# A change to a kernel

A Trainium2 kernel in raw Bass. Each change is traced through the code before it is run; then its result is given, and at the end why.

## The reference

~~~python
import numpy as np
import jax
import jax.numpy as jnp
def _softmax(x, axis=-1):
    return jax.nn.softmax(x, axis=axis)
def _gelu(x):
    return jax.nn.gelu(x, approximate=True)
def _silu(x):
    return jax.nn.silu(x)
def _sigmoid(x):
    return jax.nn.sigmoid(x)
def _layernorm(x, axis=-1, eps=1e-05):
    m = jnp.mean(x, axis=axis, keepdims=True)
    v = jnp.var(x, axis=axis, keepdims=True)
    return (x - m) / jnp.sqrt(v + eps)
def _scatter_add(tgt, idx, src, axis=0):
    return tgt.at[idx].add(src)
def _segment_sum(src, seg, n):
    return jax.ops.segment_sum(src, seg, n)
kernel_name = 'mk_prb_d1_jaxref_r4_607e33'
def setup_inputs(seed: int=0):
    np.random.seed(seed)
    _w = jnp.asarray
    def _L0_attn_setup():
        import jax, jax.numpy as jnp
        import numpy as np
        EMBED_DIM = 256
        NUM_HEADS = 16
        HEAD_DIM = EMBED_DIM // NUM_HEADS
        SCALING = HEAD_DIM ** (-0.5)
        key = jax.random.key(seed)
        k1, k2, k3, k4, k5 = jax.random.split(key, 5)
        B, S, E, H = (2, 512, EMBED_DIM, NUM_HEADS)
        x = jax.random.normal(k1, (B, S, E), dtype=jnp.float32)
        W_A = jax.random.normal(k2, (H, E), dtype=jnp.float32) * E ** (-0.5)
        W_V = jax.random.normal(k3, (E, E), dtype=jnp.float32) * E ** (-0.5)
        W_O = jax.random.normal(k4, (E, E), dtype=jnp.float32) * E ** (-0.5)
        b_O = jax.random.normal(k5, (E,), dtype=jnp.float32) * 0.01
        return {'x': x, 'W_A': W_A, 'W_V': W_V, 'W_O': W_O, 'b_O': b_O}
    _L0_attn_in = _L0_attn_setup()
    def _L0_ffn_setup():
        import jax, jax.numpy as jnp
        import numpy as np
        B, S, D, E, K = (4, 512, 256, 8, 2)
        H = 4 * D
        key = jax.random.key(seed)
        k0, k1, k2, k3 = jax.random.split(key, 4)
        x = jax.random.normal(k0, (B, S, D), dtype=jnp.float32)
        router_w = jax.random.normal(k1, (E, D), dtype=jnp.float32) * 0.02
        w1 = jax.random.normal(k2, (E, H, D), dtype=jnp.float32) * 0.02
        w2 = jax.random.normal(k3, (E, D, H), dtype=jnp.float32) * 0.02
        return {'x': x, 'router_w': router_w, 'w1': w1, 'w2': w2}
    _L0_ffn_in = _L0_ffn_setup()
    _d = {'L0_attn_x': _L0_attn_in['x'], 'L0_attn_W_A': _L0_attn_in['W_A'], 'L0_attn_W_V': _L0_attn_in['W_V'], 'L0_attn_W_O': _L0_attn_in['W_O'], 'L0_attn_b_O': _L0_attn_in['b_O'], 'L0_ffn_router_w': _L0_ffn_in['router_w'], 'L0_ffn_w1': _L0_ffn_in['w1'], 'L0_ffn_w2': _L0_ffn_in['w2']}
    _x0 = _d['L0_attn_x']
    _d['L0_attn_x'] = jax.random.normal(jax.random.fold_in(jax.random.key(seed), 1), (4, 1024, 256), dtype=_x0.dtype)
    del _x0
    return _d
def reference(L0_attn_x, L0_attn_W_A, L0_attn_W_V, L0_attn_W_O, L0_attn_b_O, L0_ffn_router_w, L0_ffn_w1, L0_ffn_w2):
    def _L0_attn_ref(x, W_A, W_V, W_O, b_O):
        import jax, jax.numpy as jnp
        import numpy as np
        EMBED_DIM = 256
        NUM_HEADS = 16
        HEAD_DIM = EMBED_DIM // NUM_HEADS
        SCALING = HEAD_DIM ** (-0.5)
        B, S, E = x.shape
        H, D = (NUM_HEADS, HEAD_DIM)
        z = jnp.einsum('bse,he->bsh', x, W_A) * SCALING
        z = jax.nn.softmax(z, axis=1)
        zp = jnp.transpose(z, (0, 2, 1))
        i = jnp.arange(S)[:, None]
        j = jnp.arange(S)[None, :]
        idx = (i - j) % S
        tril = (j <= i).astype(x.dtype)
        roll = zp[:, :, idx] * tril
        v = jnp.einsum('bse,fe->bsf', x, W_V).reshape(B, S, H, D)
        out = jnp.einsum('bhij,bjhd->bihd', roll, v).reshape(B, S, E)
        return jnp.einsum('bse,fe->bsf', out, W_O) + b_O
    def _L0_ffn_ref(x, router_w, w1, w2):
        import jax, jax.numpy as jnp
        import numpy as np
        B, S, D, E, K = (4, 512, 256, 8, 2)
        H = 4 * D
        b, s, d = x.shape
        e = router_w.shape[0]
        logits = jnp.einsum('bsd,ed->bse', x, router_w)
        probs = jax.nn.softmax(logits, axis=-1)
        topk_vals, topk_idx = jax.lax.top_k(probs, K)
        x_flat = x.reshape(b * s, d)
        vals = topk_vals.reshape(b * s, K)
        idx = topk_idx.reshape(b * s, K)
        out = jnp.zeros_like(x_flat)
        for eid in range(e):
            w = jnp.sum(jnp.where(idx == eid, vals, jnp.zeros((), x.dtype)), axis=-1)
            h = jax.nn.gelu(x_flat @ w1[eid].T, approximate=False)
            y = h @ w2[eid].T
            out = out + w[:, None] * y
        return out.reshape(b, s, d)
    x = L0_attn_x
    xn = _layernorm(x, axis=-1)
    x = x + _L0_attn_ref(xn, L0_attn_W_A, L0_attn_W_V, L0_attn_W_O, L0_attn_b_O) + _L0_ffn_ref(xn, L0_ffn_router_w, L0_ffn_w1, L0_ffn_w2)
    return x
_drawn_inputs = setup_inputs
def setup_inputs(seed=0):
    import zlib
    import numpy as np
    out = dict(_drawn_inputs(seed))
    spreads = {}
    factors = {'L0_attn_W_A': 2.862, 'L0_attn_b_O': 5.825}
    for name, (base, spread) in spreads.items():
        noise = np.random.default_rng([zlib.crc32(name.encode()), seed]).standard_normal(out[name].shape)
        drawn = base * np.exp(spread * noise) if base else spread * noise
        out[name] = jnp.asarray(drawn.astype(out[name].dtype))
    for name, factor in factors.items():
        out[name] = (out[name] * factor).astype(out[name].dtype)
    return out
~~~

## The kernel

This version passes the check below. Parts that the changes do not touch are left out, as marked.

~~~python
from contextlib import ExitStack
import concourse.bass as bass
from concourse import mybir
F32 = mybir.dt.float32
F16 = mybir.dt.float16
BF16 = mybir.dt.bfloat16
I32 = mybir.dt.int32
U32 = mybir.dt.uint32
ALU = mybir.AluOpType
ACT = mybir.ActivationFunctionType
AX = mybir.AxisListType
P = 128
B, S, D = 4, 1024, 256
NH, HD = 16, 16
NE, H = 8, 1024
TOK = B * S
NT = TOK // P
NJ = S // P
KD = D // P
KH = H // P
NP = 32
TS = 256
NTILE = (2 * TOK) // TS + NE - 1
NCOL = NTILE * TS // P
ROW = D + NE
PADROWS = 2 * P
NZ = S + P
HG = NH // NJ
NU = B * NJ
SH = 6
MAYBE = NU + NJ - SH
PC = 2
PIECE = 1024
NPIECE = NE * 4
PRE = 4
KB = 16
NBLK = 2 * NT // KB
NPAIR = NT // 2
BIG = 1e30
SCALE = float(HD) ** -0.5
EPS = 1e-5
C_ID, C_S, C_PAD, C_KEY, C_E = 0, P, P + NTILE, P + NTILE + NCOL, P + NTILE + NCOL + NE
C_F = C_E + NE
C_UT, C_ONE, C_NI = 0, P, 2 * P
C_B = 3 * P
C_TOK, C_IA, C_IR = 0, 2 * NT, 2 * NT + NCOL * KB
C_H = C_IR + P * KB
def build(nc, x, wlz, wvT, woT, b_o, w1T, w2T, const_f, const_b, const_h, zeros, out):
    x_g = x.rearrange("(b t p) d -> t p b d", p=P, t=NJ)
    x_cp = x.rearrange("(b a r) d -> b a (r d)", a=P, b=B)
    out_b = out[0:TOK, :].rearrange("(b a r) d -> b a (r d)", a=P, b=B)
    out_pair = out[0:TOK, :].rearrange("(g t p) d -> g p t d", p=P, t=2)
    w1_v = w1T.rearrange("e (k p) h -> e k p h", p=P)
    w2_v = w2T.rearrange("e (f c p) d -> e f p c d", p=P, f=2)
    with ExitStack() as ctx:
        xn_dram = nc.dram_tensor("xn_table", [TOK + PADROWS, ROW], F32).ap()
        z_dram = nc.dram_tensor("z_reversed", [B, NJ, HG, 2, NZ], BF16).ap()
        v_dram = nc.dram_tensor("v_halves", [P, 2 * NH * NJ * HD], BF16).ap()
        xn_g = xn_dram[0:TOK, :].rearrange("(b t p) d -> t p b d", p=P, t=NJ)
        xn_w8 = xn_dram[0:TOK, :].rearrange("(b t p) d -> p t b d", p=P, t=NJ)
        cursor = [16512]
        def sb(name, shape, dt, zone=None):
            size = 4 if dt in (F32, I32, U32) else 2
            for n in shape[1:]:
                size *= n
            c = cursor if zone is None else zone
            t = nc.alloc_sbuf_tensor_at(name, shape, dt, offset=c[0])
            c[0] += (size + 31) // 32 * 32
            return t
        w1_at = cursor[0]
        w1s = sb("w1s", [P, NE, 2, KD, H], BF16)
        w2_at = cursor[0]
        w2s = sb("w2s", [P, NE, KH, 2 * D], BF16)
        EXP = 2 * KD * H * 2
        xnT = sb("xnT", [P, NPAIR, 2 * D], F32, [w1_at + 4 * EXP])
        vtmp = sb("v_split3", [P, 2, NH, NJ, HD], BF16, [w1_at + 3 * EXP])
        ch = sb("const_h", [P, C_H], F16, [w1_at + 2 * EXP])
        xw = sb("x_normed", [P, NT, D], F32, [w2_at + 3 * EXP])
        zone = [w2_at + 3 * EXP]
        ohr = sb("onehot_r", [P, 2, P, KB], F16, zone)
        oha = sb("onehot_a", [P, 2, NCOL, KB], F16, zone)
        ohv = sb("onehot_v", [P, 2, NCOL, KB], F16, zone)
        ge = sb("tile_ge", [P, 2, NTILE, NE], F32, zone)
        idf = sb("list_f", [P, 2, NCOL], F32, zone)
        stage = [sb(f"w_stage{i}", [P, PIECE], F32, [w2_at + at * EXP + half * EXP // 2])
# ... lines 86 to 88 left out
        zone = [cursor[0]]
        vs = sb("v_split", [P, 3, 2, NH, NJ, HD], BF16)
        av = sb("attn_conv", [P, 3, 2, NH * HD, NJ // 2], F32, zone)
        assert zone[0] == cursor[0]
        zone = [cursor[0]]
        at = sb("attn_rows", [P, 4, D], F32, zone)
        y = sb("y", [P, 2, D], F32, zone)
        bo = sb("b_o", [P, D], F32, zone)
        xs = sb("x_sorted", [P, 2, 2, ROW], F32, zone)
        wo = sb("w_o", [P, KD, D], F32, zone)
        xT = sb("xT_split", [P, 2, KD, TS], BF16, zone)
        act = sb("gelu", [P, 2, 2 * TS], F32, zone)
        gh = sb("gelu_hi", [P, KH, TS], BF16, zone)
        gl_at = zone[0]
        gl = sb("gelu_lo", [P, KH, TS], BF16, zone)
        main_end = zone[0]
        zone = [cursor[0]]
# ... lines 106 to 109 left out
        t8 = sb("route_t8", [P, NT, NE], F32, zone)
# ... lines 111 to 123 left out
        zone = [gl_at]
# ... lines 125 to 145 left out
        tei = sb("tile_place", [P, NTILE + 1], I32)
        idt = sb("list", [P, NCOL], U32)
        g8 = sb("gate8", [P, 2, NE], F32)
        gate = sb("gate", [P, 2], F32)
        assert cursor[0] <= nc.sbuf_usable_end, (cursor[0], nc.sbuf_usable_end)
        bank = [ctx.enter_context(nc.psum_tensor(f"bank{i}", [P, 512], F32)) for i in range(4)]
        psz = ctx.enter_context(nc.psum_tensor("bank45", [P, 2, 512], F32))
        bank6 = ctx.enter_context(nc.psum_tensor("bank6", [P, 512], F32))
        bank7 = ctx.enter_context(nc.psum_tensor("bank7", [P, 512], F32))
        ps_t = (bank[0], bank[1], bank6, bank7)
        ps_lg = (bank[2], bank[3])
        ps_v = ps_t
        ps_cnt = bank[2][:, 0:2 * NE]
        ps_list = bank[2][:, P:P + NCOL]
        ps_h = [bank[0], bank[1], bank[2], bank[0]]
        ps_c = bank[3][:, 0:HG * P].rearrange("p (i c) -> p i c", c=HG * HD)
        ps_y = [psz[:, 0, 0:D], psz[:, 1, 0:D]]
        ps_x = bank6
        ps_ot, ps_o = bank7[:, 0:D], bank7[:, D:2 * D]
        ident = cf[:, C_ID:C_ID + P]
        def sems(text):
            return [ctx.enter_context(nc.semaphore(n)) for n in text.split()]
        cf_in, cb_in, ch_in, wcat_in, wv_in, wo_in, pads_out, x_out, xn_out, z_out, w8_out = sems(
            "cf_in cb_in ch_in wcat_in wv_in wo_in pads_out x_out xn_out z_out w8_out")
# ... lines 170 to 172 left out
        g_in = sems("g_in0 g_in1")
        v3_moved, acc_out = sems("v3_moved acc_out")
        consts_done, zpad_done, stats_done, aggr_done, std_done, rstd_done, coef_done, xn_done = sems(
            "consts_done zpad_done stats_done aggr_done std_done rstd_done coef_done xn_done")
# ... lines 177 to 179 left out
        ztp_done, zmax_done, zneg_done, zexp_done, zrec_done, zhi_done, zsplit_done = sems(
            "ztp_done zmax_done zneg_done zexp_done zrec_done zhi_done zsplit_done")
        route, rsub_done, route_exp, mask_done, gates_done, cnt_done, order_done = sems(
            "route rsub_done route_exp mask_done gates_done cnt_done order_done")
        cols_done, ohv_done, rows_done, listmm_done, list_done, tiles_done = sems(
            "cols_done ohv_done rows_done listmm_done list_done tiles_done")
        xtp_done, xhi_done, xlo_done, g1_done, gelu_done, glo_done, g2_done, y_done = sems(
            "xtp_done xhi_done xlo_done g1_done gelu_done glo_done g2_done y_done")
        g8_done, gate_done, conv_done, aoevac_done, aotp_done, aoT_done, wo_done, at_done = sems(
            "g8_done gate_done conv_done aoevac_done aotp_done aoT_done wo_done at_done")
        def evac_wait(eng, i):
            if i % 4 == 3:
                eng.wait_ge(evac_dve, i // 4 + 1)
            else:
                eng.wait_ge(evac_act, i - i // 4 + 1)
        def w_piece(place, q):
            if q < 2:
                return w1s[:, place, 0, q], w1s[:, place, 1, q], lambda s: s[:, :]
            half = w2s[:, place, (q - 2) * KH // 2:(q - 1) * KH // 2]
            return half[:, :, 0:D], half[:, :, D:2 * D], lambda s: s[:, :].rearrange("p (c d) -> p c d", d=D)
        def v_place(b):
            return vtmp if b == B - 1 else vs[:, b % (B - 1)]
        def acc_before(n):
            return 2 * n + min(max(n - 2, 0), NU) // 2
        def conv_at(n):
            if n < 4:
                return [PC + 2 * n, PC + 2 * n + 1]
            return [n + SH] if n + SH < NU else []
        def proj_at(n):
            if n < 4:
                return [0, 1] if n == 3 else []
            return [n - 2] if n - 2 < NU else []
        def for_tiles(eng, run):
            def units(n):
                run(n, [divmod(u, NJ) for u in conv_at(n)], [divmod(u, NJ) for u in proj_at(n)])
            for n in range(MAYBE):
                units(n)
            eng.wait_ge(tiles_done, 1)
            used = eng.value_load(tei[0:1, NTILE:NTILE + 1], min_val=2 * TOK // TS, max_val=NTILE)
            for n in range(MAYBE, NTILE):
                with eng.If(used > n):
                    units(n)
        block = ctx.enter_context(nc.Block())
        @block.sync
        def _(sp):
            def x_load(g):
                sp.dma_start(xw[:, B * g:B * (g + 1), :], x_g[g]).then_inc(x_in[g], 16)
            x_load(0)
            sp.dma_start(cf[:, :], const_f).then_inc(cf_in, 16)
            x_load(1)
            sp.dma_start(wcat[:, :, :], wlz.rearrange("(k p) n -> p k n", p=P)).then_inc(wcat_in, 16)
            for g in range(2, NJ):
                x_load(g)
            sp.dma_start(wv[:, :, :], wvT.rearrange("(k p) n -> p k n", p=P)).then_inc(wv_in, 16)
            sp.dma_start(cb[:, :], const_b).then_inc(cb_in, 16)
            sp.dma_start(ch[:, :], const_h).then_inc(ch_in, 16)
            for g in range(NJ):
                sp.wait_ge(xn_done, B * (g + 1))
                sp.dma_start(xn_g[g, :, :, 0:D], xw[:, B * g:B * (g + 1), :]).then_inc(xn_out, 16)
            sp.dma_start(xn_dram[TOK:TOK + PADROWS, :], zeros).then_inc(pads_out, 16)
            sp.dma_start(out[TOK:TOK + PADROWS, :], zeros[:, 0:D]).then_inc(pads_out, 16)
            sp.wait_ge(gates_done, 1)
            for j in range(NJ):
                sp.dma_start(xn_w8[:, j, :, D:ROW], t8[:, B * j:B * (j + 1), :]).then_inc(w8_out, 16)
            def load_piece(c):
                e = sp.value_load(e8i[0:1, 2, c // 4:c // 4 + 1], min_val=0, max_val=NE - 1)
                if c > PRE:
                    sp.wait_ge(wlo_done, c)
                _hi, _lo, view = w_piece(c // 4, c % 4)
                src = w1_v[e, c % 4] if c % 4 < 2 else w2_v[e, c % 4 - 2]
                sp.dma_start(view(stage[min(c, PRE)]), src).then_inc(stage_in[min(c, PRE)], 16)
            def toeplitz(u):
                src = z_dram[u // NJ, u % NJ]
                src = bass.AP(src.tensor, src.offset, [[1, P], [NZ, HG * 2], [1, S]])
                sp.dma_start(tz[:, u % 2].rearrange("p h l s -> p (h l) s"), src).then_inc(T_in[u % 2], 16)
            sp.wait_ge(order_done, 1)
            for c in range(PRE):
                load_piece(c)
            sp.wait_ge(zsplit_done, 1)
            for b in range(B):
                sp.dma_start(z_dram[b].rearrange("u h l s -> (u h) l s"), zhl[NP * b:NP * b + NH, :, :]
                             ).then_inc(z_out, 16)
            sp.wait_ge(z_out, 16 * B)
            for u in range(2):
                toeplitz(u)
            load_piece(PRE)
            sp.wait_ge(list_done, 1)
            sp.dma_start(wo[:, :, :], woT.rearrange("(k p) n -> p k n", p=P)).then_inc(wo_in, 16)
            sp.dma_start(bo[:, :], b_o.partition_broadcast(P)).then_inc(wo_in, 16)
            sp.wait_ge(vlo_done, NPAIR)
            sp.dma_start(v_dram[:, :], vtmp[:, :, :, :, :].rearrange("p l h j d -> p (l h j d)")
                         ).then_inc(v3_moved, 16)
            def reload(u):
                if u + 2 < NU:
                    sp.wait_ge(conv_done, u + 1)
                    toeplitz(u + 2)
            for u in range(PC):
                reload(u)
            for n in range(MAYBE):
                if 0 < n and n + PRE < NPIECE:
                    load_piece(n + PRE)
                for u in conv_at(n):
                    reload(u)
                if n == NJ + 1:
                    sp.wait_ge(aotp_done, NJ)
                    sp.wait_ge(v3_moved, 16)
                    sp.dma_start(vs[:, 0].rearrange("p l h j d -> p (l h j d)"),
                                 v_dram[:, :]).then_inc(v3_moved, 16)
        @block.gpsimd
        def _(pool):
            nc.gpsimd.memset(zhl[:, :, S:NZ], 0.0).then_inc(zpad_done, 1)
            for q in range(B):
                pool.wait_ge(x_in[2 * q + 1], 16)
                nc.gpsimd.dma_start(out_b[q], x_cp[q]).then_inc(x_out, 16)
            def gather(n):
                for m in range(2):
                    nc.gpsimd.indirect_dma_start(
                        out=xs[:, n % 2, m, :], out_offset=None, in_=xn_dram[:, :],
                        in_offset=bass.IndirectOffsetOnAxis(ap=idt[:, 2 * n + m:2 * n + m + 1], axis=0),
                    ).then_inc(g_in[n % 2], 16)
            def tile(n, convs, projs):
                ahead = acc_before(n)
                if n + 2 < NTILE:
                    pool.wait_ge(gate_done, n + 1)
                    pool.wait_ge(xtp_done, n + 1)
                    gather(n + 2)
                if projs and projs[-1][1] % 2 == 1:
                    add_rows(*projs[-1], ahead)
                    ahead = ahead + 1
                for m in range(2):
                    pool.wait_ge(y_done, 2 * n + m + 1)
                    if n == 0:
                        pool.wait_ge(x_out, 16 * B)
                    if m == 0 and n > 0:
                        pool.wait_ge(acc_out, 16 * ahead)
                    nc.gpsimd.indirect_dma_start(
                        out=out[:, :], out_offset=bass.IndirectOffsetOnAxis(
                            ap=idt[:, 2 * n + m:2 * n + m + 1], axis=0),
                        in_=y[:, m, :], in_offset=None, compute_op=ALU.add,
                    ).then_inc(acc_out, 16)
                if n >= MAYBE - 1:
                    pool.wait_ge(acc_out, 16 * acc_before(n + 1))
            def add_rows(b, j, ahead):
                pool.wait_ge(at_done, NJ * b + j + 1)
                pool.wait_ge(acc_out, 16 * ahead)
                k = (j - 1) % 4
                nc.gpsimd.dma_start(out_pair[(NJ // 2) * b + j // 2], at[:, k:k + 2, :],
                                    accum_op=ALU.add).then_inc(acc_out, 16)
            pool.wait_ge(xn_out, 16 * NJ)
            pool.wait_ge(w8_out, 16 * NJ)
            pool.wait_ge(pads_out, 32)
            pool.wait_ge(z_out, 16 * B)
            pool.wait_ge(list_done, 1)
            gather(0)
            gather(1)
            for_tiles(pool, tile)
        @block.scalar
        def _(a):
            def std_of(g):
                a.wait_ge(aggr_done, B * (g + 1))
                nc.scalar.activation(std[:, B * g:B * (g + 1)], mv[:, B * g:B * (g + 1), 1], ACT.Sqrt,
                                     bias=eps[:, :]).then_inc(std_done, 1)
            def norm(t):
                if t % B == 0:
                    a.wait_ge(coef_done, t // B + 1)
                nc.scalar.activation(xw[:, t, :], xw[:, t, :], ACT.Identity, bias=nmr[:, t:t + 1],
                                     scale=rstd[:, t:t + 1]).then_inc(xn_done, 1)
            def turned_in(i):
                if i % 4 == 3:
                    return
                a.wait_ge(tp_done, i + 1)
                nc.scalar.activation(xnT[:, i, :], ps_t[i % 4][:, :], ACT.Copy).then_inc(evac_act, 1)
            def v_hi(i):
                a.wait_ge(vmm_done, i + 1)
                b, j = i // 4, 2 * (i % 4)
                nc.scalar.activation(v_place(b)[:, 0, :, j:j + 2, :].rearrange("p h j d -> p j h d"),
                                     ps_v[i % 4].rearrange("p (j h d) -> p j h d", j=2, h=NH),
                                     ACT.Copy).then_inc(vhi_done, 1)
            def v_lo(i):
                a.wait_ge(vneg_done, i + 1)
                b, j = i // 4, 2 * (i % 4)
                nc.scalar.activation(v_place(b)[:, 1, :, j:j + 2, :].rearrange("p h j d -> p j h d"),
                                     ps_v[i % 4].rearrange("p (j h d) -> p j h d", j=2, h=NH),
                                     ACT.Copy).then_inc(vlo_done, 1)
            def split_hi(n, place, q):
                hi, _lo, view = w_piece(place, q)
                if n < 0:
                    a.wait_ge(stage_in[n + PRE], 16)
                    s = stage[n + PRE]
                else:
                    a.wait_ge(stage_in[PRE], 16 * (n + 1))
                    s = stage[PRE]
                nc.scalar.activation(hi, view(s), ACT.Copy).then_inc(whi_done, 1)
            def evacuate(u, b, j):
                a.wait_ge(conv_done, u + 1)
                dst = av[:, b % (B - 1), :, HG * HD * j:HG * HD * (j + 1), :].rearrange("p f c i -> p f i c")
                nc.scalar.activation(dst, ps_c.rearrange("p (f i) c -> p f i c", f=2),
                                     ACT.Copy).then_inc(aoevac_done, 1)
# ... lines 378 to 380 left out
            for g in range(NJ):
                for t in range(B * g, B * (g + 1)):
                    norm(t)
                if g + 1 < NJ:
                    std_of(g + 1)
                if g >= 1:
                    turned_in(2 * g - 2)
                    turned_in(2 * g - 1)
                if g == 6:
                    a.wait_ge(lg_done, NT // 2)
                    nc.scalar.activation(lgz[:, 0:NT // 2, :].rearrange("p t n -> p (t n)"), ps_lg[0][:, :],
                                         ACT.Copy).then_inc(lgA_done, 1)
            turned_in(NPAIR - 2)
            turned_in(NPAIR - 1)
            for i in range(NPAIR):
# ... lines 396 to 410 left out
                                         scale=zst[:, 3:4]).then_inc(zhi_done, 1)
                if i >= NPAIR - PRE:
                    c = i - (NPAIR - PRE)
                    split_hi(c - PRE, 0, c)
            v_lo(NPAIR - 1)
            nc.scalar.activation(warm[:, :], eps[:, :], ACT.Gelu)
            def x_hi(n):
                a.wait_ge(xtp_done, n + 1)
                nc.scalar.activation(xT[:, 0].rearrange("p k n -> p (k n)"), ps_x[:, :],
                                     ACT.Copy).then_inc(xhi_done, 1)
            def turned(b, j):
                a.wait_ge(aotp_done, NJ * b + j + 1)
                nc.scalar.activation(aoT[:, :, ::-1], ps_ot.rearrange("p (k n) -> p k n", k=KD),
                                     ACT.Copy).then_inc(aoT_done, 1)
            def tile(n, convs, projs):
                for q in range(4):
                    a.wait_ge(g1_done, 4 * n + q + 1)
                    if n > 0 or q >= 2:
                        a.wait_ge(glo_done, 4 * n + q - 1)
                    nc.scalar.activation(act[:, q % 2, :], ps_h[q][:, :], ACT.Gelu)
                    nc.scalar.activation(gh[:, 2 * q:2 * q + 2, :].rearrange("p c n -> p (c n)"), ps_h[q][:, :],
                                         ACT.Gelu).then_inc(gelu_done, 1)
                if len(convs) == 2:
                    evacuate(NJ * convs[0][0] + convs[0][1], *convs[0])
                if n + 1 < NTILE:
                    x_hi(n + 1)
                if projs:
                    turned(*projs[0])
                if convs:
                    evacuate(NJ * convs[-1][0] + convs[-1][1], *convs[-1])
                if len(projs) == 2:
                    turned(*projs[1])
                if n + PRE < NPIECE:
                    split_hi(n, *divmod(n + PRE, 4))
            x_hi(0)
            for u in range(PC):
                evacuate(u, 0, u)
            a.wait_ge(xn_out, 16 * NJ)
            for_tiles(a, tile)
        @block.tensor
        def _(pe):
            def turn(i):
                pe.wait_ge(xn_done, 2 * i + 2)
                if i >= 4:
                    evac_wait(pe, i - 4)
# ... lines 456 to 481 left out
            def minus_hi(i):
                b, j = i // 4, 2 * (i % 4)
                pe.wait_ge(vhi_done, i + 1)
                nc.tensor.matmul(ps_v[i % 4].rearrange("p (j h d) -> p j h d", j=2, h=NH), cb[:, C_NI:C_NI + P],
                                 v_place(b)[:, 0, :, j:j + 2, :].rearrange("p h j d -> p j h d"),
                                 start=False, stop=True, skip_group_check=True).then_inc(vneg_done, 1)
# ... lines 488 to 532 left out
            def convolve(u, b, j):
                pe.wait_ge(T_in[j % 2], 16 * (NJ // 2 * b + j // 2) + 16)
                if b == B - 1 and j == 0:
                    pe.wait_ge(v3_moved, 32)
                if u > 0:
                    pe.wait_ge(aoevac_done, u)
                for h in range(HG):
                    for k in range(NJ):
                        for tl, vl in ((0, 0), (0, 1), (1, 0)):
                            v = vs[:, b % (B - 1), vl, HG * j + h, 0:NJ - k, :]
                            ins = nc.tensor.matmul(ps_c[:, k:NJ, h * HD:(h + 1) * HD],
                                                   tz[:, j % 2, h, tl, (NJ - 1 - k) * P:(NJ - k) * P],
                                                   v,
                                                   start=(k == 0 and tl + vl == 0),
                                                   stop=(k == NJ - 1 and tl == 1), skip_group_check=True)
                ins.then_inc(conv_done, 1)
            def x_turn(n):
                pe.wait_ge(g_in[n % 2], 32 * (n // 2) + 32)
                if n > 0:
                    pe.wait_ge(xlo_done, n)
                for k in range(KD):
                    for m in range(2):
                        ins = nc.tensor.transpose(ps_x[:, k * TS + m * P:k * TS + (m + 1) * P],
                                                  xs[:, n % 2, m, k * P:(k + 1) * P], ident)
                ins.then_inc(xtp_done, 1)
            def turn_out(b, j):
                if j == 0:
                    pe.wait_ge(aoevac_done, NJ * b + NJ)
                if b + j > 0:
                    pe.wait_ge(at_done, NJ * b + j)
                for c in range(KD):
                    ins = nc.tensor.transpose(ps_ot[:, c * P:(c + 1) * P],
                                              av[:, b % (B - 1), j // 4, c * P:(c + 1) * P, j % 4], ident)
                ins.then_inc(aotp_done, 1)
            def project_out(b, j):
                pe.wait_ge(aoT_done, NJ * b + j + 1)
                for c in range(KD):
                    ins = nc.tensor.matmul(ps_o, aoT[:, c, :], wo[:, c, :], start=(c == 0), stop=(c == KD - 1))
                ins.then_inc(wo_done, 1)
            def tile(n, convs, projs):
                e = pe.value_load(tei[0:1, n:n + 1], min_val=0, max_val=NE - 1)
                pe.wait_ge(xlo_done, n + 1)
                split = 4 * (n // 4)
                if n < NPIECE:
                    pe.wait_ge(wlo_done, split + 2)
                for q in range(4):
                    if q == 3:
                        pe.wait_ge(gelu_done, 4 * n + 1)
                    elif n > 0:
                        pe.wait_ge(gelu_done, 4 * n if q == 0 else 4 * n + q - 3)
                    for c in (2 * q, 2 * q + 1):
                        o = ps_h[q][:, (c % 2) * TS:(c % 2 + 1) * TS]
                        for k in range(KD):
                            for wl, xl in ((0, 0), (0, 1), (1, 0)):
                                ins = nc.tensor.matmul(o, w1s[:, e, wl, k, c * P:(c + 1) * P], xT[:, xl, k, :],
                                                       start=(k == 0 and wl + xl == 0),
                                                       stop=(k == KD - 1 and wl == 1))
                    ins.then_inc(g1_done, 1)
                if len(convs) == 2:
                    convolve(NJ * convs[0][0] + convs[0][1], *convs[0])
                if n + 1 < NTILE:
                    x_turn(n + 1)
                if n == 3:
                    pe.wait_ge(wo_in, 32)
                if projs:
                    turn_out(*projs[0])
                if convs:
                    convolve(NJ * convs[-1][0] + convs[-1][1], *convs[-1])
                if projs and convs:
                    project_out(*projs[0])
                if len(projs) == 2:
                    turn_out(*projs[1])
                if n < NPIECE:
                    pe.wait_ge(wlo_done, split + 4)
                for m in range(2):
                    if n > 0:
                        pe.wait_ge(y_done, 2 * n + m - 1)
                    for c in range(KH):
                        if m == 0 and c % 2 == 0:
                            pe.wait_ge(glo_done, 4 * n + c // 2 + 1)
                        hi, lo = gh[:, c, m * P:(m + 1) * P], gl[:, c, m * P:(m + 1) * P]
                        nc.tensor.matmul(ps_y[m], hi, w2s[:, e, c, D:2 * D], start=(c == 0), stop=False)
                        nc.tensor.matmul(ps_y[m], hi, w2s[:, e, c, 0:D], start=False, stop=False)
                        ins = nc.tensor.matmul(ps_y[m], lo, w2s[:, e, c, 0:D], start=False, stop=(c == KH - 1))
                    ins.then_inc(g2_done, 1)
                    if m == 0 and projs and (len(projs) == 2 or not convs):
                        project_out(*projs[-1])
            convolve(0, 0, 0)
            pe.wait_ge(vlo_done, NPAIR)
            x_turn(0)
            convolve(1, 0, 1)
            pe.wait_ge(tiles_done, 1)
            for_tiles(pe, tile)
        @block.vector
        def _(v):
            nc.vector.memset(eps[:, :], EPS).then_inc(consts_done, 1)
# ... lines 629 to 632 left out
            def stats(t):
                if t % B == 0:
                    v.wait_ge(x_in[t // B], 16)
                nc.vector.bn_stats(st[:, t % NJ, :], xw[:, t, :]).then_inc(stats_done, 1)
            def aggr(t):
                v.wait_ge(stats_done, t + 1)
                nc.vector.bn_aggr(mv[:, t, :], st[:, t % NJ, :]).then_inc(aggr_done, 1)
            def coefs(g):
                lo, hi = B * g, B * (g + 1)
                v.wait_ge(std_done, g + 1)
                nc.vector.reciprocal(rstd[:, lo:hi], std[:, lo:hi]).then_inc(rstd_done, 1)
                v.wait_ge(rstd_done, g + 1)
                nc.vector.scalar_tensor_tensor(nmr[:, lo:hi], mv[:, lo:hi, 0], -1.0, rstd[:, lo:hi],
                                               ALU.mult, ALU.mult).then_inc(coef_done, 1)
            def turned_in(i):
                v.wait_ge(tp_done, i + 1)
                nc.vector.tensor_copy(xnT[:, i, :], ps_t[i % 4][:, :]).then_inc(evac_dve, 1)
            for t in range(NT):
                stats(t)
                if t >= 1:
                    aggr(t - 1)
                if t % B == 1 and t > B:
                    coefs(t // B - 1)
                if t % NJ == NJ - 1 and t > NJ:
                    turned_in(4 * (t // NJ) - 1)
            aggr(NT - 1)
            coefs(NJ - 1)
            turned_in(NPAIR - 1)
            v.wait_ge(lg_done, NT)
            nc.vector.tensor_copy(lgz[:, NT // 2:NT, :].rearrange("p t n -> p (t n)"), ps_lg[1][:, :]
                                  ).then_inc(lgB_done, 1)
            done = [0]
            def step(ins):
                done[0] += 1
                ins.then_inc(route, 1)
                v.wait_ge(route, done[0])
            def wide(col):
                return col.unsqueeze(2).to_broadcast([P, NT, NE])
# ... lines 671 to 675 left out
            def flat(z):
                return z[:, :, :].rearrange("p a b -> p (a b)")
# ... lines 678 to 773 left out
            step(nc.vector.tensor_reduce(tef[:, NTILE:NTILE + 1], e[0], AX.X, ALU.add))
            nc.vector.tensor_copy(tei[:, :], tef[:, :]).then_inc(tiles_done, 1)
            def split_lo(n, place, q):
                hi, lo, view = w_piece(place, q)
                v.wait_ge(whi_done, n + PRE + 1)
                s = stage[n + PRE] if n < 0 else stage[PRE]
                nc.vector.tensor_tensor(lo, view(s), hi, ALU.subtract).then_inc(wlo_done, 1)
            def x_lo(n):
                v.wait_ge(xhi_done, n + 1)
                nc.vector.tensor_tensor(xT[:, 1].rearrange("p k n -> p (k n)"), ps_x[:, :],
                                        xT[:, 0].rearrange("p k n -> p (k n)"), ALU.subtract).then_inc(xlo_done, 1)
            def gates(n):
                v.wait_ge(g_in[n % 2], 32 * (n // 2) + 32)
                nc.vector.tensor_tensor(g8[:, :, :], xs[:, n % 2, :, D:ROW],
                                        teoh[:, n:n + 1, :].to_broadcast([P, 2, NE]),
                                        ALU.mult).then_inc(g8_done, 1)
                v.wait_ge(g8_done, n + 1)
                nc.vector.tensor_reduce(gate[:, :], g8[:, :, :], AX.X, ALU.add).then_inc(gate_done, 1)
            def rows(b, j):
                v.wait_ge(wo_done, NJ * b + j + 1)
                nc.vector.tensor_tensor(at[:, j % 4, :], ps_o, bo[:, :], ALU.add).then_inc(at_done, 1)
            def tile(n, convs, projs):
                for q in range(4):
                    v.wait_ge(gelu_done, 4 * n + q + 1)
                    nc.vector.tensor_tensor(gl[:, 2 * q:2 * q + 2, :].rearrange("p c n -> p (c n)"),
                                            act[:, q % 2, :],
                                            gh[:, 2 * q:2 * q + 2, :].rearrange("p c n -> p (c n)"),
                                            ALU.subtract).then_inc(glo_done, 1)
                more = n + 1 < NTILE
                if more:
                    x_lo(n + 1)
                if n == 3:
                    v.wait_ge(wo_in, 32)
                if projs and convs:
                    rows(*projs[0])
                if n + PRE < NPIECE:
                    split_lo(n, *divmod(n + PRE, 4))
                for m in range(2):
                    v.wait_ge(g2_done, 2 * n + m + 1)
                    if n > 0:
                        v.wait_ge(acc_out, 16 * acc_before(n))
                    nc.vector.tensor_scalar(y[:, m, :], ps_y[m], gate[:, m:m + 1], None,
                                            ALU.mult).then_inc(y_done, 1)
                    if m == 0 and projs and (len(projs) == 2 or not convs):
                        rows(*projs[-1])
                if more:
                    gates(n + 1)
            for q in range(PRE):
                split_lo(q - PRE, 0, q)
            x_lo(0)
            gates(0)
            for_tiles(v, tile)
def kernel(**inputs):
    import numpy as np
    import ml_dtypes
    import concourse.bacc as bacc
    from concourse import mybir as mb
    from concourse.bass_utils import run_bass_kernel_spmd as run
    cf = np.zeros((P, C_F), np.float32)
    cf[:, C_ID:C_ID + P] = np.eye(P)
    cf[:, C_S:C_S + NTILE] = np.arange(NTILE)
    cf[:, C_PAD:C_PAD + NCOL] = TOK // 2 + (np.arange(NCOL) % 2)[None, :] * P + np.arange(P)[:, None]
    cf[:, C_KEY:C_KEY + NE] = NE - 1 - np.arange(NE)
    cf[:, C_E:C_E + NE] = np.arange(NE)
    cb = np.zeros((P, C_B), np.float32)
    cb[:, C_UT:C_UT + P] = np.triu(np.ones((P, P)), 1)
    cb[:, C_ONE:C_ONE + P] = 1
    cb[:, C_NI:C_NI + P] = -np.eye(P)
    cb = cb.astype(ml_dtypes.bfloat16)
    tok = np.arange(NT) % B * S + np.arange(NT) // B * P
    tok = tok[None, :] + np.arange(P)[:, None] - TOK // 2
    ch = np.zeros((P, C_H), np.float16)
    ch[:, C_TOK:C_TOK + 2 * NT] = np.repeat(tok + (tok >= 0), 2, axis=1)
    ch[:, C_IA:C_IA + NCOL * KB] = np.repeat(np.arange(NCOL), KB)
    ch[:, C_IR:C_IR + P * KB] = np.repeat(np.arange(P) + 1, KB)
    def laid(a, *order):
        a = np.asarray(a)
        return np.ascontiguousarray(a.transpose(order) if order else a)
    wlz = np.zeros((D, NP), np.float32)
    wlz[:, 0:NH] = laid(inputs["L0_attn_W_A"], 1, 0)
    wlz[:, NH:NH + NE] = laid(inputs["L0_ffn_router_w"], 1, 0)
    arrays = {
        "x": laid(inputs["L0_attn_x"]).reshape(TOK, D),
        "wlz": wlz,
        "wvT": laid(inputs["L0_attn_W_V"], 1, 0),
        "woT": laid(inputs["L0_attn_W_O"], 1, 0),
        "b_o": laid(inputs["L0_attn_b_O"]),
        "w1T": laid(inputs["L0_ffn_w1"], 0, 2, 1),
        "w2T": laid(inputs["L0_ffn_w2"], 0, 2, 1),
        "const_f": cf,
        "const_b": cb,
        "const_h": ch,
        "zeros": np.zeros((PADROWS, ROW), np.float32),
    }
    nc = bacc.Bacc("TRN2", target_bir_lowering=False, num_devices=1)
    args = [nc.dram_tensor(n, a.shape, mb.dt.from_np(a.dtype), kind="ExternalInput").ap() for n, a in arrays.items()]
    args.append(nc.dram_tensor("out", (TOK + PADROWS, D), F32, kind="ExternalOutput").ap())
    build(nc, *args)
    r = run(nc, [arrays], core_ids=[0])
    return r.results[0]["out"][0:TOK].reshape(B, S, D)
~~~

## The check

Each version is built for the chip and then run in the instruction-level simulator with its race detector on. The run must end, and the outputs must be finite and agree with the reference within bounds. A version can fail by a data race, a semaphore race, a deadlock, NaN or inf, wrong values, a read of memory that it has not written, or a refusal by the build. The simulator fills memory that was never written with NaN and refuses most reads of bytes that still belong to an earlier tile. The race detector takes semaphore waits and drains, with what follows from them, as order. Queue order serves between TensorE's matmuls and transposes, except in the row-tile case below; on another engine it does not order a compute instruction's write after an earlier compute instruction's read, whatever the distance. It also counts as data races, when nothing orders them, two engines on one PSUM bank and 32-partition quadrant, reads included; two matmuls from different row tiles of one tiling mode into one bank and quadrant; and two Pool instructions in which different Q7 cores both read or both write the same 16 partitions, the cores being counted from each operand's start partition. A wait on an engine's compute instruction covers its earlier compute instructions. Most reads of SBUF or PSUM bytes last written under another tensor's name are refused, padding included.

## Change 1, to the kernel above

~~~diff
--- before.py
+++ after.py
@@ -6,6 +6,7 @@
 BF16 = mybir.dt.bfloat16
 I32 = mybir.dt.int32
 U32 = mybir.dt.uint32
+U16 = mybir.dt.uint16
 ALU = mybir.AluOpType
 ACT = mybir.ActivationFunctionType
 AX = mybir.AxisListType
@@ -22,7 +23,7 @@
 TS = 256
 NTILE = (2 * TOK) // TS + NE - 1
 NCOL = NTILE * TS // P
-ROW = D + NE
+ROW = 2 * D + 2 * NE
 PADROWS = 2 * P
 NZ = S + P
 HG = NH // NJ
@@ -53,7 +54,7 @@
     w1_v = w1T.rearrange("e (k p) h -> e k p h", p=P)
     w2_v = w2T.rearrange("e (f c p) d -> e f p c d", p=P, f=2)
     with ExitStack() as ctx:
-        xn_dram = nc.dram_tensor("xn_table", [TOK + PADROWS, ROW], F32).ap()
+        xn_dram = nc.dram_tensor("xn_table", [TOK + PADROWS, ROW], U16).ap()
         z_dram = nc.dram_tensor("z_reversed", [B, NJ, HG, 2, NZ], BF16).ap()
         v_dram = nc.dram_tensor("v_halves", [P, 2 * NH * NJ * HD], BF16).ap()
         xn_g = xn_dram[0:TOK, :].rearrange("(b t p) d -> t p b d", p=P, t=NJ)
@@ -76,6 +77,7 @@
         vtmp = sb("v_split3", [P, 2, NH, NJ, HD], BF16, [w1_at + 3 * EXP])
         ch = sb("const_h", [P, C_H], F16, [w1_at + 2 * EXP])
         xw = sb("x_normed", [P, NT, D], F32, [w2_at + 3 * EXP])
+        xh = [sb(f"x_halves{i}", [P, NT // 2, 2, D], BF16, [at]) for i, at in enumerate((w1_at, w2_at))]
         zone = [w2_at + 3 * EXP]
         ohr = sb("onehot_r", [P, 2, P, KB], F16, zone)
         oha = sb("onehot_a", [P, 2, NCOL, KB], F16, zone)
@@ -94,7 +96,7 @@
         at = sb("attn_rows", [P, 4, D], F32, zone)
         y = sb("y", [P, 2, D], F32, zone)
         bo = sb("b_o", [P, D], F32, zone)
-        xs = sb("x_sorted", [P, 2, 2, ROW], F32, zone)
+        xs = sb("x_sorted", [P, 2, 2, ROW], U16, zone)
         wo = sb("w_o", [P, KD, D], F32, zone)
         xT = sb("xT_split", [P, 2, KD, TS], BF16, zone)
         act = sb("gelu", [P, 2, 2 * TS], F32, zone)
@@ -160,7 +162,6 @@
         ps_h = [bank[0], bank[1], bank[2], bank[0]]
         ps_c = bank[3][:, 0:HG * P].rearrange("p (i c) -> p i c", c=HG * HD)
         ps_y = [psz[:, 0, 0:D], psz[:, 1, 0:D]]
-        ps_x = bank6
         ps_ot, ps_o = bank7[:, 0:D], bank7[:, D:2 * D]
         ident = cf[:, C_ID:C_ID + P]
         def sems(text):
@@ -183,8 +184,8 @@
             "route rsub_done route_exp mask_done gates_done cnt_done order_done")
         cols_done, ohv_done, rows_done, listmm_done, list_done, tiles_done = sems(
             "cols_done ohv_done rows_done listmm_done list_done tiles_done")
-        xtp_done, xhi_done, xlo_done, g1_done, gelu_done, glo_done, g2_done, y_done = sems(
-            "xtp_done xhi_done xlo_done g1_done gelu_done glo_done g2_done y_done")
+        xT_in, hl_hi, hl_done, g1_done, gelu_done, glo_done, g2_done, y_done = sems(
+            "xT_in hl_hi hl_done g1_done gelu_done glo_done g2_done y_done")
         g8_done, gate_done, conv_done, aoevac_done, aotp_done, aoT_done, wo_done, at_done = sems(
             "g8_done gate_done conv_done aoevac_done aotp_done aoT_done wo_done at_done")
         def evac_wait(eng, i):
@@ -234,13 +235,14 @@
             sp.dma_start(cb[:, :], const_b).then_inc(cb_in, 16)
             sp.dma_start(ch[:, :], const_h).then_inc(ch_in, 16)
             for g in range(NJ):
-                sp.wait_ge(xn_done, B * (g + 1))
-                sp.dma_start(xn_g[g, :, :, 0:D], xw[:, B * g:B * (g + 1), :]).then_inc(xn_out, 16)
-            sp.dma_start(xn_dram[TOK:TOK + PADROWS, :], zeros).then_inc(pads_out, 16)
+                sp.wait_ge(hl_done, g + 1)
+                k = B * (g % (NJ // 2))
+                sp.dma_start(xn_g[g, :, :, 0:2 * D], xh[2 * g // NJ][:, k:k + B].rearrange("p t l d -> p t (l d)").bitcast(U16)).then_inc(xn_out, 16)
+            sp.dma_start(xn_dram[TOK:TOK + PADROWS, :], zeros.bitcast(U16)).then_inc(pads_out, 16)
             sp.dma_start(out[TOK:TOK + PADROWS, :], zeros[:, 0:D]).then_inc(pads_out, 16)
             sp.wait_ge(gates_done, 1)
             for j in range(NJ):
-                sp.dma_start(xn_w8[:, j, :, D:ROW], t8[:, B * j:B * (j + 1), :]).then_inc(w8_out, 16)
+                sp.dma_start(xn_w8[:, j, :, 2 * D:ROW], t8[:, B * j:B * (j + 1), :].bitcast(U16)).then_inc(w8_out, 16)
             def load_piece(c):
                 e = sp.value_load(e8i[0:1, 2, c // 4:c // 4 + 1], min_val=0, max_val=NE - 1)
                 if c > PRE:
@@ -252,6 +254,15 @@
                 src = z_dram[u // NJ, u % NJ]
                 src = bass.AP(src.tensor, src.offset, [[1, P], [NZ, HG * 2], [1, S]])
                 sp.dma_start(tz[:, u % 2].rearrange("p h l s -> p (h l) s"), src).then_inc(T_in[u % 2], 16)
+            def x_turn(n):
+                sp.wait_ge(g_in[n % 2], 32 * (n // 2) + 32)
+                if n > 0:
+                    sp.wait_ge(g1_done, 4 * n)
+                for m in range(2):
+                    sp.dma_start(xT[:, :, :, m * P:(m + 1) * P].rearrange("p l k n -> p (l k) n"),
+                                 xs[:, n % 2, m, 0:2 * D].bitcast(BF16), transpose=True).then_inc(xT_in, 16)
+                if n >= MAYBE:
+                    sp.wait_ge(xT_in, 32 * (n + 1))
             sp.wait_ge(order_done, 1)
             for c in range(PRE):
                 load_piece(c)
@@ -264,6 +275,7 @@
                 toeplitz(u)
             load_piece(PRE)
             sp.wait_ge(list_done, 1)
+            x_turn(0)
             sp.dma_start(wo[:, :, :], woT.rearrange("(k p) n -> p k n", p=P)).then_inc(wo_in, 16)
             sp.dma_start(bo[:, :], b_o.partition_broadcast(P)).then_inc(wo_in, 16)
             sp.wait_ge(vlo_done, NPAIR)
@@ -278,6 +290,7 @@
             for n in range(MAYBE):
                 if 0 < n and n + PRE < NPIECE:
                     load_piece(n + PRE)
+                x_turn(n + 1)
                 for u in conv_at(n):
                     reload(u)
                 if n == NJ + 1:
@@ -285,6 +298,11 @@
                     sp.wait_ge(v3_moved, 16)
                     sp.dma_start(vs[:, 0].rearrange("p l h j d -> p (l h j d)"),
                                  v_dram[:, :]).then_inc(v3_moved, 16)
+            sp.wait_ge(tiles_done, 1)
+            used = sp.value_load(tei[0:1, NTILE:NTILE + 1], min_val=2 * TOK // TS, max_val=NTILE)
+            for n in range(MAYBE, NTILE - 1):
+                with sp.If(used > n):
+                    x_turn(n + 1)
         @block.gpsimd
         def _(pool):
             nc.gpsimd.memset(zhl[:, :, S:NZ], 0.0).then_inc(zpad_done, 1)
@@ -301,7 +319,7 @@
                 ahead = acc_before(n)
                 if n + 2 < NTILE:
                     pool.wait_ge(gate_done, n + 1)
-                    pool.wait_ge(xtp_done, n + 1)
+                    pool.wait_ge(xT_in, 32 * (n + 1))
                     gather(n + 2)
                 if projs and projs[-1][1] % 2 == 1:
                     add_rows(*projs[-1], ahead)
@@ -344,6 +362,11 @@
                     a.wait_ge(coef_done, t // B + 1)
                 nc.scalar.activation(xw[:, t, :], xw[:, t, :], ACT.Identity, bias=nmr[:, t:t + 1],
                                      scale=rstd[:, t:t + 1]).then_inc(xn_done, 1)
+            def halves_hi(g):
+                k = B * (g % (NJ // 2))
+                a.wait_ge(xn_done, B * (g + 1))
+                nc.scalar.activation(xh[2 * g // NJ][:, k:k + B, 0, :], xw[:, B * g:B * (g + 1), :],
+                                     ACT.Copy).then_inc(hl_hi, 1)
             def turned_in(i):
                 if i % 4 == 3:
                     return
@@ -386,6 +409,7 @@
                 if g >= 1:
                     turned_in(2 * g - 2)
                     turned_in(2 * g - 1)
+                halves_hi(g)
                 if g == 6:
                     a.wait_ge(lg_done, NT // 2)
                     nc.scalar.activation(lgz[:, 0:NT // 2, :].rearrange("p t n -> p (t n)"), ps_lg[0][:, :],
@@ -414,10 +438,6 @@
                     split_hi(c - PRE, 0, c)
             v_lo(NPAIR - 1)
             nc.scalar.activation(warm[:, :], eps[:, :], ACT.Gelu)
-            def x_hi(n):
-                a.wait_ge(xtp_done, n + 1)
-                nc.scalar.activation(xT[:, 0].rearrange("p k n -> p (k n)"), ps_x[:, :],
-                                     ACT.Copy).then_inc(xhi_done, 1)
             def turned(b, j):
                 a.wait_ge(aotp_done, NJ * b + j + 1)
                 nc.scalar.activation(aoT[:, :, ::-1], ps_ot.rearrange("p (k n) -> p k n", k=KD),
@@ -432,8 +452,6 @@
                                          ACT.Gelu).then_inc(gelu_done, 1)
                 if len(convs) == 2:
                     evacuate(NJ * convs[0][0] + convs[0][1], *convs[0])
-                if n + 1 < NTILE:
-                    x_hi(n + 1)
                 if projs:
                     turned(*projs[0])
                 if convs:
@@ -442,7 +460,6 @@
                     turned(*projs[1])
                 if n + PRE < NPIECE:
                     split_hi(n, *divmod(n + PRE, 4))
-            x_hi(0)
             for u in range(PC):
                 evacuate(u, 0, u)
             a.wait_ge(xn_out, 16 * NJ)
@@ -546,15 +563,6 @@
                                                    start=(k == 0 and tl + vl == 0),
                                                    stop=(k == NJ - 1 and tl == 1), skip_group_check=True)
                 ins.then_inc(conv_done, 1)
-            def x_turn(n):
-                pe.wait_ge(g_in[n % 2], 32 * (n // 2) + 32)
-                if n > 0:
-                    pe.wait_ge(xlo_done, n)
-                for k in range(KD):
-                    for m in range(2):
-                        ins = nc.tensor.transpose(ps_x[:, k * TS + m * P:k * TS + (m + 1) * P],
-                                                  xs[:, n % 2, m, k * P:(k + 1) * P], ident)
-                ins.then_inc(xtp_done, 1)
             def turn_out(b, j):
                 if j == 0:
                     pe.wait_ge(aoevac_done, NJ * b + NJ)
@@ -571,7 +579,7 @@
                 ins.then_inc(wo_done, 1)
             def tile(n, convs, projs):
                 e = pe.value_load(tei[0:1, n:n + 1], min_val=0, max_val=NE - 1)
-                pe.wait_ge(xlo_done, n + 1)
+                pe.wait_ge(xT_in, 32 * (n + 1))
                 split = 4 * (n // 4)
                 if n < NPIECE:
                     pe.wait_ge(wlo_done, split + 2)
@@ -590,8 +598,6 @@
                     ins.then_inc(g1_done, 1)
                 if len(convs) == 2:
                     convolve(NJ * convs[0][0] + convs[0][1], *convs[0])
-                if n + 1 < NTILE:
-                    x_turn(n + 1)
                 if n == 3:
                     pe.wait_ge(wo_in, 32)
                 if projs:
@@ -619,7 +625,6 @@
                         project_out(*projs[-1])
             convolve(0, 0, 0)
             pe.wait_ge(vlo_done, NPAIR)
-            x_turn(0)
             convolve(1, 0, 1)
             pe.wait_ge(tiles_done, 1)
             for_tiles(pe, tile)
@@ -644,6 +649,12 @@
                 v.wait_ge(rstd_done, g + 1)
                 nc.vector.scalar_tensor_tensor(nmr[:, lo:hi], mv[:, lo:hi, 0], -1.0, rstd[:, lo:hi],
                                                ALU.mult, ALU.mult).then_inc(coef_done, 1)
+            def halves_lo(g):
+                k = B * (g % (NJ // 2))
+                half = xh[2 * g // NJ]
+                v.wait_ge(hl_hi, g + 1)
+                nc.vector.tensor_tensor(half[:, k:k + B, 1, :], xw[:, B * g:B * (g + 1), :], half[:, k:k + B, 0, :],
+                                        ALU.subtract).then_inc(hl_done, 1)
             def turned_in(i):
                 v.wait_ge(tp_done, i + 1)
                 nc.vector.tensor_copy(xnT[:, i, :], ps_t[i % 4][:, :]).then_inc(evac_dve, 1)
@@ -655,8 +666,12 @@
                     coefs(t // B - 1)
                 if t % NJ == NJ - 1 and t > NJ:
                     turned_in(4 * (t // NJ) - 1)
+                if t % B == 3 and t >= 3 * B:
+                    halves_lo(t // B - 3)
             aggr(NT - 1)
             coefs(NJ - 1)
+            for g in range(NJ - 3, NJ):
+                halves_lo(g)
             turned_in(NPAIR - 1)
             v.wait_ge(lg_done, NT)
             nc.vector.tensor_copy(lgz[:, NT // 2:NT, :].rearrange("p t n -> p (t n)"), ps_lg[1][:, :]
@@ -778,13 +793,9 @@
                 v.wait_ge(whi_done, n + PRE + 1)
                 s = stage[n + PRE] if n < 0 else stage[PRE]
                 nc.vector.tensor_tensor(lo, view(s), hi, ALU.subtract).then_inc(wlo_done, 1)
-            def x_lo(n):
-                v.wait_ge(xhi_done, n + 1)
-                nc.vector.tensor_tensor(xT[:, 1].rearrange("p k n -> p (k n)"), ps_x[:, :],
-                                        xT[:, 0].rearrange("p k n -> p (k n)"), ALU.subtract).then_inc(xlo_done, 1)
             def gates(n):
                 v.wait_ge(g_in[n % 2], 32 * (n // 2) + 32)
-                nc.vector.tensor_tensor(g8[:, :, :], xs[:, n % 2, :, D:ROW],
+                nc.vector.tensor_tensor(g8[:, :, :], xs[:, n % 2, :, 2 * D:ROW].bitcast(F32),
                                         teoh[:, n:n + 1, :].to_broadcast([P, 2, NE]),
                                         ALU.mult).then_inc(g8_done, 1)
                 v.wait_ge(g8_done, n + 1)
@@ -800,8 +811,6 @@
                                             gh[:, 2 * q:2 * q + 2, :].rearrange("p c n -> p (c n)"),
                                             ALU.subtract).then_inc(glo_done, 1)
                 more = n + 1 < NTILE
-                if more:
-                    x_lo(n + 1)
                 if n == 3:
                     v.wait_ge(wo_in, 32)
                 if projs and convs:
@@ -820,7 +829,6 @@
                     gates(n + 1)
             for q in range(PRE):
                 split_lo(q - PRE, 0, q)
-            x_lo(0)
             gates(0)
             for_tiles(v, tile)
 def kernel(**inputs):
@@ -863,7 +871,7 @@
         "const_f": cf,
         "const_b": cb,
         "const_h": ch,
-        "zeros": np.zeros((PADROWS, ROW), np.float32),
+        "zeros": np.zeros((PADROWS, ROW // 2), np.float32),
     }
     nc = bacc.Bacc("TRN2", target_bir_lowering=False, num_devices=1)
     args = [nc.dram_tensor(n, a.shape, mb.dt.from_np(a.dtype), kind="ExternalInput").ap() for n, a in arrays.items()]
~~~

### Trace

1. Hunks in order.
- U16 is added. `ROW` goes 264 F32 to 528 U16, and `xn_table` becomes U16.
- `xh[0]` at `w1_at` and `xh[1]` at `w2_at`, each [P,16,2,256] BF16.
- `xs` becomes U16, and `ps_x` (bank 6) goes.
- `xtp/xhi/xlo_done` become `xT_in/hl_hi/hl_done`.
- SP stores halves, pads and gates through bitcasts. It gains `x_turn` (transposing DMAs into `xT`) and a conditional tail over `tei`.
- Pool waits on `xT_in`.
- ACT gains `halves_hi` and loses `x_hi`.
- PE loses `x_turn` and waits on `xT_in`.
- DVE gains `halves_lo`, loses `x_lo`, and `gates` reads a bitcast.
- `zeros` is [256, 264] F32.

2. Sizes and views. A row is 512 half elements plus 16 U16 (8 F32), so 528 U16 = 1056 bytes, as before. `xs` is 2*2*528*2 = 4224 bytes, as before, so later offsets do not move. `zeros.bitcast(U16)` gives 528 columns, and `zeros[:, 0:D]` still gives 256. The gate view `2 * D:ROW` starts at byte 1024 and its strides are even in U16, so the F32 view has 8 aligned elements per row. The views close.

3. Where does `xh` lie? EXP = 2*2*1024*2 = 8192 bytes. Each `xh` is 16*2*256*2 = 16384 bytes: places 0 and 1 of `w1s`, and places 0 and 1 of `w2s`. `ch` starts at w1 place 2, `vtmp` is place 3, `xnT` is 4 to 7, and `xw` is w2 places 3 to 6. No overlap with these. The (at, half) pairs of `stage` are left out, so whether a staging buffer lies in w2 place 1 cannot be told.

4. Split of the halves. For g=0, `halves_hi` waits `xn_done` 4 and writes `xh[0][:, 0:4, 0, :]`. `halves_lo(0)` waits `hl_hi` 1 and writes level 1. For g=5, k = 4 in `xh[1]`. For g=7, k = 12. SP waits `hl_done` g+1 and copies `xh[2*g//NJ][:, k:k+B]` as [P,4,512], matching `xn_g[g, :, :, 0:2*D]`. DVE runs g = 0..4 at t = 15,19,23,27,31 and 5..7 after the loop, so all eight run. Both inputs are SBUF from partition 0, and the types match what `split_lo` uses.

5. Can this prologue lock? `halves_lo(0)` at t=15 needs ACT group 0, which needs `coefs(0)` at t=5 and, for `std_of(1)`, `aggr(7)` at t=8. `halves_lo(4)` at t=31 needs ACT group 4: `coefs(4)` at t=21, `aggr(23)` at t=24, and `turned_in(6)`. `halves_lo(7)` needs `coefs(7)`, which comes before it, and ACT's `turned_in(13)`, whose turn needs evacuation 9. Logits for tiles 0..15 need evacuations 0..7, where DVE did 7 at t=23. DVE's `turned_in(15)` comes later and none of these need it. No cycle appears in the printed lines.

6. Reuse of `xw`. `ohr` and its neighbours overlie it. ACT's new read is covered by DVE's `hl_hi` wait. DVE's own read is covered by later `step` waits (`route`), since a wait covers earlier instructions. `xw` is no longer a DMA source.

7. Reuse of `xh` by the weights. `split_hi(c - PRE, 0, c)` on ACT writes `w1s[:, 0, 0, q]` over `xh[0]` and place 0 of `w2s` over `xh[1]`. The reader to be ordered is the `xn_out` DMA. ACT's printed `a.wait_ge(xn_out, 16 * NJ)` comes only after these four pieces. `stage_in` follows SP's issue of the stores; the Trainium skill on DMA says completion is not FIFO per issuing engine. Order may also come through a hidden wait. In the passing code the `xn_out` DMA read `xw`, which DVE's one-hots overwrite, so an `xn_out` wait had to reach DVE before them. ACT would inherit it at i = 12 if `vmm_done` or a z wait lies behind the list blocks. Those lines (one_hots, list_block, values) are left out. The question stays open; it is the riskiest reuse.

8. The transposing DMA. Source `xs[:, n % 2, m, 0:2*D].bitcast(BF16)` is [128,512]; element l*256+k*128+p goes to block l*2+k, partition p. The destination view "(l k)" has stride 256 elements per block, which merges, and is [128,4,128]. This is `xT[p, l, k, m*P+n]`, what the matmuls read. The skill's constraints hold: SP is HWDGE, 2-byte data, 128 partitions, SBUF destination. Source offsets are multiples of 1056 = 33*32 bytes, and destinations of 256 bytes, so 32-byte alignment holds. Only SP transposes, so there is one stream. Values equal the earlier ones: a transpose moves exact bits and the split is elementwise.

9. `xT_in` counting. `x_turn(n)` issues two DMAs after `g1_done` 4n. PE's tile n-1 matmuls follow `pe.wait_ge(xT_in, 32 * n)`, so the old count is complete before the new increments. n=0: PE waits 32. n=17: 576. n=38: 1248. Each wait needs the full total of both, and Pool's wait uses the same total. `g1_done` 4n also orders the overwrite of `xT` after tile n-1's reads.

10. `xs` reuse. `gather(n+2)` waits `gate_done` n+1 and `xT_in` 32(n+1): both readers of slot n%2 finished. SP's `g_in` wait has passed by then, so `gather(n+2)` cannot meet it.

11. Does the SP queue lock now that it waits on `g1_done`? Trip 0: `x_turn(1)` waits `g1_done` 4 of tile 0; tile 0's convolutions 2 and 3 use matrices from the prologue `reload(0)`, `reload(1)`. Trip 3 reloads 8 and 9, issuing matrices 10 and 11; tile 4 uses 10. Trip 10: `load_piece(14)` waits `wlo_done` 14, DVE's tile 9, whose split comes before its g2 wait. `x_turn(11)` waits 44, PE's tile 10, whose weights were split earlier. `gather(11)` comes in Pool's tile 9 after tile 8's outputs. Trip 9's `aotp_done` 8 comes in tile 9. No cycle.

12. Tail. NTILE = 39 and MAYBE = 34. The plain loop turns 1..34, the conditional one 35..38 under `used > n`. That matches PE's tile n+1 needing it. `x_turn(34)` also meets `if n >= MAYBE` and waits 1120, so it is not left in flight. `tiles_done` precedes the `tei` load.

13. Waits that left with the removed blocks. PE lost the ACT and DVE order of `xlo_done`, but `wlo_done` 2 covers DVE's prologue and through `whi_done` ACT's, and `vlo_done` 16 covers the bank readers. `g8` reuse: DVE's wait on `gelu_done` for q=3 follows ACT's `glo_done` 4n+2, issued after `gates(n)`. That closes too. `at` reuse rests on `acc_out` at tile n-1.

14. Earlier first write of `xT`. `x_turn(0)` now writes right after `list_done` and `g_in`, before SP's `vlo_done` wait. `xT` shares bytes with prologue buffers whose layout is left out. `wo` directly below and `xs` are already written from `list_done` on, and SP has also waited `zsplit_done` and `z_out`. Nothing printed puts a live buffer there.

15. Weighing. Printed parts agree in shape, count and order. The riskiest new access is ACT's place-0 weight writes over `xh` while `xn_out` may be reading; next is the earlier `xT` write. For the first, one support is indirect: DVE's one-hots already needed `xn_out`, and the `vmm_done` chain can carry it. For `xT` itself `sp.wait_ge(g1_done, 4 * n)` closes. The forecast leans to a pass, with a data race as the main alternative.

Verdict before the run: it passes the check (chance of passing: 66 in 100).

### Result

The version passed the check. It also gave the right result on a Trainium2 chip.

## Why change 1 passed

A near version produced NaN or inf:

~~~text
NonfiniteError: route_t8_83 has 5 nan elements, 0.06103515625%
~~~

From that version to this one:

~~~diff
--- before.py
+++ after.py
@@ -7,4 +7,5 @@
 I32 = mybir.dt.int32
 U32 = mybir.dt.uint32
+U16 = mybir.dt.uint16
 ALU = mybir.AluOpType
 ACT = mybir.ActivationFunctionType
@@ -54,5 +55,5 @@
     w2_v = w2T.rearrange("e (f c p) d -> e f p c d", p=P, f=2)
     with ExitStack() as ctx:
-        xn_dram = nc.dram_tensor("xn_table", [TOK + PADROWS, ROW], BF16).ap()
+        xn_dram = nc.dram_tensor("xn_table", [TOK + PADROWS, ROW], U16).ap()
         z_dram = nc.dram_tensor("z_reversed", [B, NJ, HG, 2, NZ], BF16).ap()
         v_dram = nc.dram_tensor("v_halves", [P, 2 * NH * NJ * HD], BF16).ap()
@@ -96,5 +97,5 @@
         y = sb("y", [P, 2, D], F32, zone)
         bo = sb("b_o", [P, D], F32, zone)
-        xs = sb("x_sorted", [P, 2, 2, ROW], BF16, zone)
+        xs = sb("x_sorted", [P, 2, 2, ROW], U16, zone)
         wo = sb("w_o", [P, KD, D], F32, zone)
         xT = sb("xT_split", [P, 2, KD, TS], BF16, zone)
@@ -237,10 +238,10 @@
                 sp.wait_ge(hl_done, g + 1)
                 k = B * (g % (NJ // 2))
-                sp.dma_start(xn_g[g, :, :, 0:2 * D], xh[2 * g // NJ][:, k:k + B].rearrange("p t l d -> p t (l d)")).then_inc(xn_out, 16)
-            sp.dma_start(xn_dram[TOK:TOK + PADROWS, :], zeros.bitcast(BF16)).then_inc(pads_out, 16)
+                sp.dma_start(xn_g[g, :, :, 0:2 * D], xh[2 * g // NJ][:, k:k + B].rearrange("p t l d -> p t (l d)").bitcast(U16)).then_inc(xn_out, 16)
+            sp.dma_start(xn_dram[TOK:TOK + PADROWS, :], zeros.bitcast(U16)).then_inc(pads_out, 16)
             sp.dma_start(out[TOK:TOK + PADROWS, :], zeros[:, 0:D]).then_inc(pads_out, 16)
             sp.wait_ge(gates_done, 1)
             for j in range(NJ):
-                sp.dma_start(xn_w8[:, j, :, 2 * D:ROW], t8[:, B * j:B * (j + 1), :].bitcast(BF16)).then_inc(w8_out, 16)
+                sp.dma_start(xn_w8[:, j, :, 2 * D:ROW], t8[:, B * j:B * (j + 1), :].bitcast(U16)).then_inc(w8_out, 16)
             def load_piece(c):
                 e = sp.value_load(e8i[0:1, 2, c // 4:c // 4 + 1], min_val=0, max_val=NE - 1)
@@ -260,5 +261,7 @@
                 for m in range(2):
                     sp.dma_start(xT[:, :, :, m * P:(m + 1) * P].rearrange("p l k n -> p (l k) n"),
-                                 xs[:, n % 2, m, 0:2 * D], transpose=True).then_inc(xT_in, 16)
+                                 xs[:, n % 2, m, 0:2 * D].bitcast(BF16), transpose=True).then_inc(xT_in, 16)
+                if n >= MAYBE:
+                    sp.wait_ge(xT_in, 32 * (n + 1))
             sp.wait_ge(order_done, 1)
             for c in range(PRE):
~~~

The easiest break is a checked float type over bytes that are not such floats. Each `xn_table` row holds 512 BF16 halves and 8 F32 gates. In the near version, `t8[:, B * j:B * (j + 1), :].bitcast(BF16)` hands the store every gate as two BF16 numbers. The low 16 bits of an F32 are mantissa bits; they are arbitrary, and read as BF16 they can show an all-ones exponent.

The message fits that read. One `t8` slice is 128 x 4 x 8 = 4096 F32, or 8192 BF16 elements, and 5/8192 is 0.06103515625%. With two gates per token, about 1024 low halves are nonzero; if their bits are even, roughly 1 in 256 is a NaN, near 4.

Here the table, `xs` and the three stores into the table are U16, which has no NaN. `xs[:, n % 2, m, 0:2 * D].bitcast(BF16)` gives the transpose only real halves, and `2 * D:ROW].bitcast(F32)` gives the gates back whole. The other difference, the `xT_in` wait under `if n >= MAYBE`, orders transposes and has no part in this message; the near version stopped before it could show whether that wait is needed. The rule, that a float view of an operand is tested for nonfinite values, is read from the message. The near version's bytes are the same, so a plain copy would probably be harmless on the chip (not run).

The trace in hindsight. The forecast was right. Step 12 is loose: `x_turn(n + 1)` runs under `used > n`, while PE's tile n+1 runs under `used > n + 1`, so SP may turn one tile that PE never uses. Its `g_in` and `g1_done` waits are still met, as the gather and tile n have run. Steps 8 and 9 carry most of it: the (l, k) block layout, and the full 32(n+1) count on `xT_in`. Step 2 checked the U16 views for size and alignment only; it never asked what the gate bytes would be under a float type, which is where the near version broke. Step 7 rested on left-out lines and a guess that an `xn_out` wait reaches ACT through the one-hots; the pass shows some order exists, not which. Steps 3 and 14 left the staging place and the bytes under `xT` open, and the pass settles both for the checker. Step 5 spoke for printed lines only, and the run did end.

To carry over. When a change packs fields of different types into one row, check under which type each copy reads every field: F32 bytes viewed as BF16 can be reported as NaN, while an unsigned view of the same bytes cannot.
